# A change to a kernel

A Trainium2 kernel in raw Bass. Each change is traced through the code before it is run; then its result is given, and at the end why.

## The inputs

From the reference program:

~~~python
kernel_name = 'mk_prb_d2_jaxref_r8_1ff470'
~~~

The reference program's inputs, by name, type and shape:

~~~text
L0_attn_x: float32 [32, 256, 128]
L0_attn_Wq: float32 [128, 128]
L0_attn_bq: float32 [128]
L0_attn_Wk: float32 [128, 128]
L0_attn_bk: float32 [128]
L0_attn_Wv: float32 [128, 128]
L0_attn_bv: float32 [128]
L0_attn_Wo: float32 [128, 128]
L0_attn_bo: float32 [128]
L0_attn_g: float32 [16]
L0_attn_Wg1: float32 [64, 128]
L0_attn_bg1: float32 [64]
L0_attn_Wg2: float32 [16, 64]
L0_attn_bg2: float32 [16]
L0_ffn_Wr1: float32 [128, 32]
L0_ffn_br1: float32 [32]
L0_ffn_Wr2: float32 [32, 8]
L0_ffn_br2: float32 [8]
L0_ffn_Ws1: float32 [128, 512]
L0_ffn_bs1: float32 [512]
L0_ffn_Ws2: float32 [512, 128]
L0_ffn_bs2: float32 [128]
L0_ffn_We1: float32 [8, 128, 512]
L0_ffn_be1: float32 [8, 512]
L0_ffn_We2: float32 [8, 512, 128]
L0_ffn_be2: float32 [8, 128]
L1_attn_A_re: float32 [128, 64]
L1_attn_A_im: float32 [128, 64]
L1_attn_log_dt: float32 [128]
L1_attn_C_re: float32 [128, 64]
L1_attn_C_im: float32 [128, 64]
L1_attn_D: float32 [128]
L1_attn_W_out: float32 [128, 256]
L1_attn_b_out: float32 [256]
L1_attn_gamma: float32 [128]
L1_attn_beta: float32 [128]
L1_ffn_attn_nw: float32 [128]
L1_ffn_attn_nb: float32 [128]
L1_ffn_wg: float32 [128, 8]
L1_ffn_inter_w: float32 [8, 128, 512]
L1_ffn_inter_b: float32 [8, 512]
L1_ffn_output_w: float32 [8, 512, 128]
L1_ffn_output_b: float32 [8, 128]
L1_ffn_res_inter_w: float32 [128, 512]
L1_ffn_res_inter_b: float32 [512]
L1_ffn_res_output_w: float32 [512, 128]
L1_ffn_res_output_b: float32 [128]
L1_ffn_res_coef: float32 [128, 2]
~~~

## The kernel

This version passes the check below. Parts that the changes do not touch are left out, as marked.

~~~python
from contextlib import ExitStack, contextmanager
import numpy as np
import concourse.bass as bass
from concourse import mybir
F32 = mybir.dt.float32
F16 = mybir.dt.float16
ALU = mybir.AluOpType
ACT = mybir.ActivationFunctionType
AX = mybir.AxisListType
P = 128
B, T, D = 32, 256, 128
TOKENS = B * T
TILES = TOKENS // P
H, DK = 16, 8
HG = 64
E = 8
EA = E + 1
INTER = 512
KI = INTER // P
CAP = TOKENS // E
R1 = 32
NS = 64
GROUP = 4
GROUPS = TILES // GROUP
GN = GROUP * P
STACK = 4 * DK
VW = 32
PAIRS = H // 2
LOW = 16
CH = 8
LEAD = 3
KPAD = P + T
WCOLS = E + 2
LOT = 256
# ... lines 35 to 41 stand in the diff
P_OUT = P_BIAS + KI
PACK = P_OUT + D
ROW_ID, ROW_DW, ROW_W2, ROW_E1 = D, D + 1, D + 2, D + 3
ROW = D + 4
TINY = 1e-24
NEWTON = 3
ROOT_STEPS = 4 + 3 * NEWTON
EPS = 1e-5
EPS_NW = 1e-12
C_ID, C_TRI, C_JREV, C_LAG, C_MASK = 0, 128, 256, 264, 296
C_COUNT = C_MASK + 128
C_TOKEN = C_COUNT + 72
C_TABLE1 = C_TOKEN + 64
C_END = C_TABLE1 + 32
R_BQKV, R_BOUT, R_GAMMA, R_BETA = 0, 384, 640, 768
R_BO = 896
R_END = R_BO + D
class Chain:
    def __init__(self, engine, sem, first=0):
        self.engine, self.sem, self.first, self.n = engine, sem, first, 0
    def did(self, instruction):
        instruction.then_inc(self.sem, 1)
        self.n += 1
    def settle(self):
        self.engine.wait_ge(self.sem, self.first + self.n)
    def link(self, instruction):
        self.did(instruction)
        self.settle()
@contextmanager
def stage(nc, prefix, names):
    sems = {n: nc.alloc_semaphore(prefix + n) for n in names}
    with nc.Block() as block:
        yield sems, block
    nc.clear_and_free_semaphores(list(sems.values()))
    nc.all_engine_barrier()
def wait_from(engine, sem, value):
    if isinstance(value, int) and value <= 0:
        return
    engine.wait_ge(sem, value)
def staggered(engine, steps, count=GROUPS, buffers=2):
    peeled = 4
    for i in range(peeled):
        for step, lag in steps:
            if i >= lag:
                step(i - lag, (i - lag) % buffers)
    with engine.Fori(0, (count - peeled) // buffers) as r:
        for u in range(buffers):
            for step, lag in steps:
                step(r * buffers + (u + peeled - lag), (u - lag) % buffers)
    for i in range(count, count + max(lag for _, lag in steps)):
        for step, lag in steps:
            if i - lag < count:
                step(i - lag, (i - lag) % buffers)
def build(nc, a, out):
    with ExitStack() as ctx:
        def sb(name, shape, dt=F32):
            return ctx.enter_context(nc.sbuf_tensor(name, shape, dt))
        ps = ctx.enter_context(nc.psum_tensor("ps", [P, 8, 512], F32))
        stream = sb("stream", [P, TILES, D])
        xT = sb("xT", [P, TOKENS])
        cst = sb("cst", [P, C_END])
        rows = sb("rows", [P, R_END])
        ident16 = sb("ident16", [P, P], F16)
        weights = sb("weights", [P, TILES, WCOLS])
        power = sb("power", [P, 2 * GROUP])
        post = sb("post", [P, 1])
        ratio = sb("ratio", [P, TILES])
        pack0 = sb("pack0", [P, PACK])
        rowbuf = sb("rowbuf", [P, TILES, ROW])
        slots = sb("slots", [P, 2, TILES], mybir.dt.int32)
        table = sb("table", [P, LOTS[0]])
        table_int = sb("table_int", [P, LOTS[0]], mybir.dt.int32)
        slot_dram = [nc.dram_tensor(f"slots{i}", [(LOTS[i] * LOT + i * TOKENS), ROW], F32).ap() for i in range(2)]
        y_dram = [nc.dram_tensor(f"y{i}", [3 * TOKENS + LOTS[i] * LOT, D], F32).ap() for i in range(2)]
        kernel_dram = nc.dram_tensor("conv_kernel", [P, KPAD], F32).ap()
        ident = cst[:, C_ID:C_ID + P]
        m = dict(ps=ps, stream=stream, xT=xT, cst=cst, rows=rows, ident=ident, ident16=ident16,
                 weights=weights, power=power, post=post, kernel_dram=kernel_dram, rowbuf=rowbuf,
                 slots=slots, table=table, table_int=table_int, slot_dram=slot_dram, y_dram=y_dram,
                 xn=rowbuf[:, :, 0:D], ratio=ratio, pack0=pack0)
# ... lines 122 to 125 left out
        m["packs_loaded"] = ctx.enter_context(nc.semaphore("packs_loaded"))
# ... lines 127 to 130 left out
        m["packs"] = sb("packs", [P, E, PACK])
        m["y"] = m["packs"][:, :, :].rearrange("p e n -> p (e n)")[:, 0:TILES * D]
# ... lines 133 to 135 left out
        with ExitStack() as layer:
            m["toeplitz"] = layer.enter_context(nc.sbuf_tensor("toeplitz", [P, LEAD, CH, T], F32))
            shared0_and_gate1(nc, a, m)
            middle(nc, a, m, out)
def head(nc, a, m, out):
# ... lines 141 to 152 left out
    with ExitStack() as ctx:
        def sb(name, shape, dt=F32):
            return ctx.enter_context(nc.sbuf_tensor(name, shape, dt))
# ... lines 156 to 175 left out
        sem, block = ctx.enter_context(stage(nc, "k_",
            ("s4_loaded", "cst_loaded", "rows_loaded", "w_loaded", "dt", "args", "expo", "sine", "pair", "pick",
                "dcol", "turned_pair", "copied", "product", "product_out", "zeroed", "cleaned", "blank", "chain",
                "ones", "power", "moments", "rstd", "xn_ready", "turned", "xT_ready", "hidden_ready", "relu_ready",
                "gelu_done", "logits") + tuple(f"x{i}" for i in range(LOADS))))
# ... lines 181 to 192 left out
        def _(sp):
            sp.dma_start(s4[:, :], a["s4"]).then_inc(sem["s4_loaded"], 16)
            for i in range(LOADS):
                some = slice(i * per_load, (i + 1) * per_load)
                sp.dma_start(stream[:, some, :], a["x"].rearrange("(t p) d -> p t d", p=P)[:, some, :])\
# ... lines 198 to 205 left out
            for k in range(SPARE):
# ... lines 207 to 468 left out
def top2(nc, a, m):
    ps, cst = m["ps"], m["cst"]
    logits = ps[:, 4, :].rearrange("p (t e) -> p t e", e=E)
    with ExitStack() as ctx:
        def sb(name, shape, dt=F32):
            return ctx.enter_context(nc.sbuf_tensor(name, shape, dt))
# ... lines 475 to 482 left out
        before = sb("before2", [P, E, TILES])
        lots = sb("lots", [P, 4, E])
        reached = sb("reached", [P, LOTS[0], E])
        sem, block = ctx.enter_context(stage(nc, "t_",
            ("loaded", "args", "expo", "gate", "gated", "mask", "counts", "chain")))
# ... lines 488 to 508 left out
        def _(dve):
# ... lines 510 to 525 left out
            c.did(tt(m["rowbuf"][:, :, ROW_DW], v[3][:, :], v[2][:, :], ALU.subtract))
# ... lines 527 to 549 left out
def attention(nc, a, m):
# ... lines 551 to 553 left out
    with ExitStack() as ctx:
        def sb(name, shape, dt=F32):
            return ctx.enter_context(nc.sbuf_tensor(name, shape, dt))
# ... lines 557 to 567 left out
        on = sb("on", [P, 2, D])
        onT = sb("onT", [P, T])
        sem, block = ctx.enter_context(stage(nc, "a_",
            ("loaded", "v_zero", "v_ready", "qk_projected", "qk_ready", "v_projected", "v_taken", "squared", "summed",
                "norms", "normal", "highs", "stacked", "q_turned", "k_turned", "q_taken", "k_taken", "scores",
                "probs", "pv", "oT_ready", "out_turned", "rsum", "on_ready", "on_turned", "onT_ready", "mixed", "added",
                "scattered")))
# ... lines 575 to 579 left out
        def _(sp):
            sp.dma_start(wqkv[:, :], a["wqkv"]).then_inc(sem["loaded"], 16)
            sp.dma_start(wo[:, :], a["wo"]).then_inc(sem["loaded"], 16)
            sp.dma_start(m["packs"][:, :, :], a["experts0"][:, 0:E, :]).then_inc(m["packs_loaded"], 16)
# ... lines 584 to 729 left out
        def _(pool):
# ... lines 731 to 733 left out
            pool.wait_ge(m["cleared"], 16 * SPARE)
# ... lines 735 to 871 left out
def grouped(nc, a, m, layer):
# ... lines 873 to 876 left out
    with ExitStack() as ctx:
        def sb(name, shape, dt=F32):
            return ctx.enter_context(nc.sbuf_tensor(f"{name}_{layer}", shape, dt))
        packs = m["packs"]
# ... lines 881 to 889 left out
        sem, block = ctx.enter_context(stage(nc, f"r{layer}_",
            ["loaded", "own_ready", "turned", "x_ready", "upped", "hidden_ready", "downed",
                "first_ready", "picked", "weight_ready", "biased", "y_ready", "y_seen", "y_free"]
               + [f"rows{j}" for j in range(UNROLL)] + [f"sent{j}" for j in range(UNROLL)]))
# ... lines 894 to 907 left out
        def _(dve):
            def get_own(t, j):
                dve.wait_ge(sem["downed"], t + 1)
                e = dve.value_load(m["table_int"][0:1, bass.ds(t, 1)], min_val=0, max_val=E - 1)
                dve.tensor_copy(own[:, j, :], packs[:, bass.ds(e, 1), :].rearrange("p e n -> p (e n)"))\
# ... lines 913 to 920 left out
                dve.tensor_tensor(weight[:, j, :], first[:, j, :], rows[:, j, :, ROW_DW], ALU.mult)\
# ... lines 922 to 925 left out
            def take_x(t, j):
# ... lines 927 to 933 left out
                ins.then_inc(sem["x_ready"], 1)
            def put_y(t, j):
# ... lines 936 to 943 left out
                ins.then_inc(sem["y_ready"], 1)
            dve.sem_inc(sem["x_ready"], 2)
            dve.sem_inc(sem["y_ready"], 2)
            dve.sem_inc(sem["weight_ready"], UNROLL)
            dve.wait_ge(sem["loaded"], 16)
            dve.wait_ge(m["packs_loaded"], 16 * (layer + 1))
            staggered(dve, [(get_own, 0), (take_x, 0), (put_y, 2)], lots, UNROLL)
        @block.gpsimd
        def _(pool):
            pool.sem_inc(sem["y_free"], UNROLL)
            def send(t, j):
                pool.wait_ge(sem["y_ready"], t + 3)
                pool.sem_inc(sem["y_seen"], 1)
                for h in range(HALVES):
                    pool.indirect_dma_start(
                        m["y_dram"][layer], bass.IndirectOffsetOnAxis(ap=where[:, j, h:h + 1], axis=0),
                        y[:, j, h, :], None).then_inc(sem[f"sent{j}"], 16)
            def free(t, j):
                pool.wait_ge(sem[f"sent{j}"], t * (16 * HALVES // UNROLL)
# ... lines 963 to 966 left out
        def _(pe):
            pe.sem_inc(sem["downed"], UNROLL)
            pe.sem_inc(sem["upped"], 4)
            def turn(t, j):
                pe.wait_ge(sem[f"rows{j}"], rows_loaded(t, j))
                pe.wait_ge(sem["x_ready"], t + 1)
# ... lines 973 to 975 left out
            def make_hidden(t, j):
                pe.wait_ge(sem["x_ready"], t + 3)
# ... lines 978 to 984 left out
            def make_out(t, j):
                pe.wait_ge(sem["hidden_ready"], t + 3)
                pe.wait_ge(sem["y_ready"], t + 1)
# ... lines 988 to 1007 left out
def shared0_and_gate1(nc, a, m):
    ps, stream, xT, ident, z = m["ps"], m["stream"], m["xT"], m["ident"], m["xn"]
    pack = m["pack0"]
    BUFFERS = 2
    EARLY = 12
    with ExitStack() as ctx:
        def sb(name, shape, dt=F32):
            return ctx.enter_context(nc.sbuf_tensor(name, shape, dt))
# ... lines 1016 to 1024 left out
        sem, block = ctx.enter_context(stage(nc, "e0_",
            ("loaded", "upped", "hidden_ready", "downed", "bias_ready", "summed", "chain", "consumed",
                "raised", "roots", "xn_ready", "z_ready", "turned", "aT_ready", "logits", "kept")
            + tuple(f"routed{u}" for u in range(BUFFERS))))
# ... lines 1029 to 1044 left out
        def _(pool):
            def shift(g):
                pool.wait_ge(sem["kept"], g + 1)
                some = stream[:, tiles(g), :]
                pool.tensor_tensor(some, some, m["rows"][:, R_BETA:R_BETA + D].unsqueeze(1)
# ... lines 1050 to 1061 left out
        def _(pe):
            def make_hidden(g, ks):
                for k in ks:
                    if g:
                        pe.wait_ge(sem["hidden_ready"], (g - 1) * KI + k + 1)
                    pe.matmul(ps[:, k, :], pack[:, P * k:P * k + P], xT[:, columns(g)],
                              start=True, stop=True).then_inc(sem["upped"], 1)
            def make_out(g):
# ... lines 1070 to 1072 left out
                for t in range(GROUP):
                    for k in range(KI):
                        n = P_DOWN + D * k
                        ins = pe.matmul(ps[:, 4, P * t:P * t + P], hidden[:, g % 2, k, P * t:P * t + P],
                                        pack[:, n:n + D], start=(k == 0), stop=(k == KI - 1))
# ... lines 1078 to 1108 left out
        def _(act):
            def activate(g, ks):
                if g >= 2 and 0 in ks:
                    act.wait_ge(sem["downed"], g - 1)
                for k in ks:
                    act.wait_ge(sem["upped"], g * KI + k + 1)
                    act.activation(hidden[:, g % 2, k, :], ps[:, k, :], ACT.Silu,
                                   bias=pack[:, P_BIAS + k:P_BIAS + k + 1]).then_inc(sem["hidden_ready"], 1)
# ... lines 1117 to 1140 left out
        def _(dve):
# ... lines 1142 to 1153 left out
                for k in range(GROUP):
                    ins = ts(xn[:, u, k, :], stream[:, g * GROUP + k, :], mv[:, u, k, 0:1],
                             roots[:, u, 0, k:k + 1], ALU.subtract, ALU.mult)
                ins.then_inc(sem["xn_ready"], 1)
                tt(m["ratio"][:, tiles(g)], spread[:, u, 1, :], roots[:, u, 1, :], ALU.mult)
                dve.wait_ge(sem["xn_ready"], g + 1)
                tt(stream[:, tiles(g), :], stream[:, tiles(g), :], xn[:, u, :, :], ALU.add).then_inc(sem["kept"], 1)
            def take_logits(bank, first, end):
                dve.wait_ge(sem["logits"], end)
                dve.tensor_copy(m["weights"][:, first * GROUP:end * GROUP, 0:E + 2],
                                ps[:, bank, 0:(end - first) * GROUP * (E + 2)].rearrange("p (k e) -> p k e", e=E + 2))
            def add_and_measure(g):
                u = g % 2
                dve.wait_ge(sem["downed"], g + 1)
                tt(result[:, :, :], ps[:, 4, :].rearrange("p (k d) -> p k d", d=D),
                   out_bias[:, :].unsqueeze(1).broadcast_to([P, GROUP, D]), ALU.add).then_inc(sem["summed"], 1)
                dve.wait_ge(sem["summed"], g + 1)
                dve.wait_ge(sem["consumed"], g + 1)
                c.link(tt(stream[:, tiles(g), :], stream[:, tiles(g), :], result[:, :, :], ALU.add))
                for k in range(GROUP):
                    ins = dve.bn_stats(stats[:, k, :], stream[:, g * GROUP + k, :])
                c.link(ins)
                dve.memset(m["post"][:, :], 0.0)
                for k in range(GROUP):
                    ins = dve.bn_aggr(mv[:, u, k, :], stats[:, k, :])
                c.link(ins)
                raised, own = spread[:, u, 0, :], spread[:, u, 1, :]
                c.link(ts(raised, mv[:, u, :, 1], EPS, None, ALU.add))
                c.link(dve.reciprocal(own, raised))
                c.link(tt(own, own, mv[:, u, :, 1], ALU.mult))
                ts(own, own, EPS_NW, None, ALU.add).then_inc(sem["raised"], 1)
            dve.wait_ge(m["pack0_loaded"], 16)
            tt(out_bias[:, :], pack[:, P_OUT:PACK], m["rows"][:, R_BO:R_BO + D], ALU.add)\
                .then_inc(sem["bias_ready"], 1)
            dve.wait_ge(sem["bias_ready"], 1)
            add_routed(0)
            for g in range(GROUPS):
                add_and_measure(g)
                if g + 1 < GROUPS:
                    add_routed(g + 1)
                normalise(g)
            take_logits(7, 0, EARLY)
            take_logits(5, EARLY, GROUPS)
def tile_of(t, k):
    return t[:, bass.ds(k, 1), :].rearrange("p k d -> p (k d)")
def moments(dve, sem, g, source, first, stats, mv, rstd, post, eps):
    for k in range(GROUP):
        ins = dve.bn_stats(stats[:, k, :], tile_of(source, first + k))
    ins.then_inc(sem["stats"], 1)
    dve.wait_ge(sem["stats"], g + 1)
    dve.memset(post[:, :], 0.0)
    for k in range(GROUP):
        ins = dve.bn_aggr(mv[:, k, :], stats[:, k, :])
    ins.then_inc(sem["moments"], 1)
    dve.wait_ge(sem["moments"], g + 1)
    dve.tensor_scalar(rstd, mv[:, :, 1], eps, None, ALU.add).then_inc(sem["raised"], 1)
def inverse_roots(c, x, guess, root):
    dve, bits = c.engine, mybir.dt.int32
    c.link(dve.tensor_scalar(x[:, :], x[:, :], TINY, None, ALU.max))
    c.link(dve.tensor_scalar(guess[:, :].bitcast(bits), x[:, :].bitcast(bits), 1, None, ALU.logical_shift_right))
    c.did(dve.tensor_scalar(root[:, :].bitcast(bits), guess[:, :].bitcast(bits), -1.0, float(0x5f3759df),
                            ALU.mult, ALU.add))
    c.link(dve.tensor_scalar(x[:, :], x[:, :], -0.5, None, ALU.mult))
    for _ in range(NEWTON):
        c.link(dve.tensor_tensor(guess[:, :], root[:, :], root[:, :], ALU.mult))
        c.link(dve.tensor_tensor(guess[:, :], guess[:, :], x[:, :], ALU.mult))
        c.link(dve.scalar_tensor_tensor(root[:, :], guess[:, :], 1.5, root[:, :], ALU.add, ALU.mult))
def inverse_root(pool, sem, g, rstd, power):
    pool.wait_ge(sem["raised"], g + 1)
    pool.tensor_tensor(rstd, rstd, power[:, 0:GROUP], ALU.pow).then_inc(sem["rstd"], 1)
def load_toeplitz(sp, m, q):
    src = bass.AP(m["kernel_dram"].tensor, q * (CH * KPAD), [[1, P], [KPAD, CH], [1, T]])
    sp.dma_start(m["toeplitz"][:, q % LEAD, :, :], src).then_inc(m[f"toeplitz{q % LEAD}"], 16)
def middle(nc, a, m, out):
    ps, stream, xT, ident, rows, cst = m["ps"], m["stream"], m["xT"], m["ident"], m["rows"], m["cst"]
    weights, z0, toeplitz, pack = m["weights"], m["xn"], m["toeplitz"], m["pack0"]
    y = m["y"].rearrange("p (t h) -> p t h", h=D)
    CHUNKS, QUADS = D // CH, CH // 4
    SHARED_OUT = 3
    CONV, TURNED = (4, 5), (6, 7)
# ... lines 1234 to 1240 stand in the diff
        def sb(name, shape, dt=F32):
            return ctx.enter_context(nc.sbuf_tensor(name, shape, dt))
        hidden = sb("h1", [P, 2, KI, GN])
        result = sb("result1", [P, GROUP, D])
        xc = sb("xc", [P, 2, CH, 2, B])
        yb = sb("yb", [P, 2, QUADS, T])
        w_out = sb("w_out", [P, 2 * D])
        nwb = sb("nwb1", [P, 2])
        stats, mv = sb("stats2", [P, GROUP, 6]), sb("mv2", [P, 3, GROUP, 2])
        rstd, offset = sb("rstd2", [P, 3, GROUP]), sb("offset2", [P, 3, GROUP])
        zeros, place1 = sb("zeros4", [P, GROUP]), sb("place1", [P, GROUP])
        token = cst[:, C_TOKEN:C_TOKEN + TILES]
        late = toeplitz[:, :, :, :].rearrange("p b c t -> p (b c t)")
        glu = late[:, 0:3 * GROUP * 2 * D].rearrange("p (u k d) -> p u k d", u=3, d=2 * D)
        n = 3 * GROUP * 2 * D
        z = late[:, n:n + 3 * GN].rearrange("p (u k d) -> p u k d", u=3, d=D)
        yT = late[:, n + 3 * GN:n + 5 * GN].rearrange("p (u n) -> p u n", u=2)
        early = lambda i, e: m["y"][:, 512 * i:512 * i + 64 * e].rearrange("p (t e) -> p t e", e=e)
        gates, mask, place, slot = (early(i, E) for i in range(4))
        before = m["y"][:, 2048:2560].rearrange("p (e t) -> p e t", e=E)
        coef = early(5, 2)
        ones = m["y"][:, 3072:3072 + P]
        v = [m["y"][:, 3584 + 64 * i:3584 + 64 * i + 64] for i in range(4)]
        total = m["y"][:, 4096:4096 + E]
        rows1 = xT[:, 0:ROW_BUFFERS * GROUP * ROW].rearrange("p (u k d) -> p u k d", u=ROW_BUFFERS, d=ROW)
        n = ROW_BUFFERS * GROUP * ROW
        xs = xT[:, n:n + 2 * GN].rearrange("p (u n) -> p u n", u=2)
# ... lines 1268 to 1277 stand in the diff
                "y_turned", "yT_ready", "projected", "biased", "tanh", "gated", "stats", "raised", "rstd", "offset",
                "normal", "scaled", "added", "scattered")))
        tiles = lambda g: slice(g * GROUP, g * GROUP + GROUP)
        @block.sync
        def _(sp):
            sp.dma_start(pack[:, :], a["experts1"][:, E, :]).then_inc(sem["loaded"], 16)
            sp.dma_start(w_out[:, :], a["w_out"]).then_inc(sem["loaded"], 16)
            sp.dma_start(nwb[:, :], a["nwb"]).then_inc(sem["loaded"], 16)
            for q in range(LEAD, CHUNKS):
                sp.wait_ge(sem["convolved"], q - LEAD + 1)
                load_toeplitz(sp, m, q)
            def store(g):
                sp.wait_ge(sem["added"], g + 1)
# ... lines 1291 to 1310 stand in the diff
        @block.gpsimd
        def _(pool):
            def take_chunk(q):
                if q >= 2:
                    pool.wait_ge(sem["convolved"], q - 1)
                for t in range(2):
                    ins = pool.tensor_tensor(
                        xc[:, q % 2, :, t, :], z0[:, t::2, q * CH:q * CH + CH].rearrange("p b c -> p c b"),
                        m["ratio"][:, t::2].unsqueeze(1).broadcast_to([P, CH, B]), ALU.mult)
                ins.then_inc(sem["xc_ready"], 1)
            def scatter(first, n):
                pool.wait_ge(sem["slots"], 1)
                for t in range(first, first + n):
                    scatter_tile(pool, m, 1, t, 0).then_inc(sem["scattered"], 16)
            def root(g):
                u = g % 3
                pool.wait_ge(sem["raised"], g + 1)
                pool.tensor_tensor(rstd[:, u, :], rstd[:, u, :], m["power"][:, 0:GROUP], ALU.pow)\
                    .then_inc(sem["rstd"], 1)
            def add(g):
                pool.wait_ge(sem["scaled"], g + 1)
                pool.wait_ge(sem["evicted"], g + 1)
                some = stream[:, tiles(g), :]
                pool.tensor_tensor(some, some, z[:, g % 3, :, :], ALU.add).then_inc(sem["added"], 1)
            take_chunk(0)
            take_chunk(1)
            for q in range(2, CHUNKS):
                take_chunk(q)
                if q >= CHUNKS - 12:
                    scatter(2 * (q - (CHUNKS - 12)), 2)
            done = 24
            for g in range(GROUPS + 3):
                if 1 <= g <= GROUPS:
                    root(g - 1)
                if g >= 3:
                    add(g - 3)
                if done < TILES:
                    scatter(done, 3)
                    done += 3
                    if done + 3 > TILES:
                        scatter(done, TILES - done)
                        done = TILES
            pool.wait_ge(sem["scattered"], 16 * TILES)
            pool.wait_ge(sem["stored"], 16 * GROUPS)
            for r in range(GROUPS):
                pool.wait_ge(sem["y_ready"], r + 1)
                for k in range(GROUP):
                    pool.indirect_dma_start(
# ... lines 1359 to 1365 stand in the diff
                pe.wait_ge(m[f"toeplitz{q % LEAD}"], 16 * (q // LEAD + 1))
                pe.wait_ge(sem["xc_ready"], q + 1)
                if q >= 2:
                    pe.wait_ge(sem["yb_ready"], q - 1)
                for k in range(QUADS):
                    bank = ps[:, CONV[q % 2], k * T:k * T + T]
                    for r in range(4):
                        pe.matmul(bank[32 * r:32 * r + 32, :], xc[:, q % 2, 4 * k + r, 0, :],
                                  toeplitz[:, q % LEAD, 4 * k + r, :], start=True, stop=False,
                                  tile_position=(0, 32 * r), skip_group_check=True)
                    for r in range(4):
                        ins = pe.matmul(bank[32 * r:32 * r + 32, 0:P], xc[:, q % 2, 4 * k + r, 1, :],
                                        toeplitz[:, q % LEAD, 4 * k + r, P:T], start=False, stop=True,
                                        tile_position=(0, 32 * r), skip_group_check=True)
                ins.then_inc(sem["convolved"], 1)
            def turn(q):
                pe.wait_ge(sem["yb_ready"], q + 1)
                if q < 2:
                    pe.wait_ge(sem["slots"], 1)
                else:
                    pe.wait_ge(sem["placed"], q - 1)
                for t in range(2):
                    for k in range(QUADS):
                        first = (t * QUADS + k) * P
                        ins = pe.transpose(ps[:, TURNED[q % 2], first:first + P], yb[:, q % 2, k, P * t:P * t + P],
                                           ident)
                ins.then_inc(sem["turned"], 1)
            def make_hidden(g):
                r = g - GROUPS
                if g == 0:
# ... lines 1396 to 1402 stand in the diff
                for k in range(KI):
                    n = g * KI + k
                    if n >= 3:
                        pe.wait_ge(sem["hidden_ready"], n - 2)
                    pe.matmul(ps[:, n % 3, :], own[:, P * k:P * k + P], x,
                              start=True, stop=True).then_inc(sem["upped"], 1)
            def make_out(g):
                own = m["packs"][:, (g - GROUPS) // PER, :] if g >= GROUPS else pack
                pe.wait_ge(sem["hidden_ready"], (g + 1) * KI)
                if g:
                    pe.wait_ge(sem["summed"], g)
                for t in range(GROUP):
                    for k in range(KI):
                        n = P_DOWN + D * k
                        ins = pe.matmul(ps[:, SHARED_OUT, P * t:P * t + P], hidden[:, g % 2, k, P * t:P * t + P],
                                        own[:, n:n + D], start=(k == 0), stop=(k == KI - 1))
                ins.then_inc(sem["downed"], 1)
            def turn_rows(r):
                pe.wait_ge(sem[f"rows{r % ROW_BUFFERS}"], 16 * (r // ROW_BUFFERS + 1))
                if r < 2:
                    pe.wait_ge(sem["biased"], GROUPS)
                else:
                    pe.wait_ge(sem["x_ready"], r - 1)
                for k in range(GROUP):
                    ins = pe.transpose(ps[:, ROW_TURN[r % 2], P * k:P * k + P],
                                       rows1[:, r % ROW_BUFFERS, k, 0:D], ident)
                ins.then_inc(sem["rows_turned"], 1)
            def half(i):
                if i == 0:
                    make_hidden(0)
                elif i == 2 * ALL - 1:
                    make_out(ALL - 1)
                elif i % 2:
                    make_hidden((i + 1) // 2)
                    if GROUPS <= (i + 1) // 2 + 1 < ALL:
                        turn_rows((i + 1) // 2 + 1 - GROUPS)
                else:
                    make_out(i // 2 - 1)
            def turn_y(g):
                if g == 0:
                    pe.wait_ge(sem["placed"], CHUNKS)
                if g >= 2:
                    pe.wait_ge(sem["yT_ready"], g - 1)
                for k in range(GROUP):
                    ins = pe.transpose(ps[:, GLU_TURN[g % 2], P * k:P * k + P], y[:, g * GROUP + k, :], ident)
                ins.then_inc(sem["y_turned"], 1)
            def project(g):
                pe.wait_ge(sem["yT_ready"], g + 1)
                if g:
                    pe.wait_ge(sem["biased"], g)
                for k in range(GROUP):
                    ins = pe.matmul(ps[:, GLU[k // 2], (k % 2) * 2 * D:(k % 2) * 2 * D + 2 * D],
                                    yT[:, g % 2, P * k:P * k + P], w_out[:, :], start=True, stop=True)
                ins.then_inc(sem["projected"], 1)
            convolve(0)
            half(0)
            count(pe, m, sem, mask, ones, COUNTS)
            half(1)
            convolve(1)
            half(2)
            for q in range(2, CHUNKS):
                turn(q - 2)
                convolve(q)
                if q % 2:
                    half(3 + q // 2 - 1)
            turn(CHUNKS - 2)
            half(10)
            turn(CHUNKS - 1)
            done = 11
            for g in range(GROUPS):
                turn_y(g)
                half(done)
                done += 1
                project(g)
                if g in (5, 11):
                    half(done)
                    done += 1
            for i in range(done, 2 * ALL):
                half(i)
        @block.scalar
        def _(act):
# ... lines 1484 to 1489 left out
            def activate(g):
                own = m["packs"][:, (g - GROUPS) // PER, :] if g >= GROUPS else pack
# ... lines 1492 to 1503 left out
            def take_yT(g):
                act.wait_ge(sem["y_turned"], g + 1)
# ... lines 1506 to 1538 left out
            done = 11
            for g in range(GROUPS):
                take_yT(g)
                if g >= 1:
                    gate(g - 1)
                half(done)
                done += 1
                if g >= 2:
                    normalise(g - 2)
                if g in (5, 11):
                    half(done)
                    done += 1
            half(done)
            gate(GROUPS - 1)
            normalise(GROUPS - 2)
            normalise(GROUPS - 1)
            for i in range(done + 1, 2 * ALL):
                half(i)
        @block.vector
        def _(dve):
            c = Chain(dve, sem["chain"])
            tt, ts, stt = dve.tensor_tensor, dve.tensor_scalar, dve.scalar_tensor_tensor
            wide = lambda t: t.unsqueeze(2).broadcast_to([P, TILES, E])
            def choose():
                jrev = cst[:, C_JREV:C_JREV + E].unsqueeze(1).broadcast_to([P, TILES, E])
                rowbuf = m["rowbuf"]
                c.did(dve.memset(ones, 1.0))
                softmax_parts(c, dve, (sem["expo"], 1), sem["args"], weights[:, :, 0:E], v[0], gates, v[1])
                softmax_parts(c, dve, (sem["expo"], 2), sem["args"], weights[:, :, E:E + 2], v[2], coef, v[3])
                first_of(c, dve, mask, gates, v[0], v[1], jrev)
                dve.engine_nop().then_inc(sem["mask"], 1)
                c.did(ts(rowbuf[:, :, ROW_E1], v[1], -1.0, float(E), ALU.mult, ALU.add))
                c.did(ts(rowbuf[:, :, ROW_ID], token, float(TOKENS), None, ALU.add))
                c.did(dve.memset(rowbuf[:, :, ROW_W2], 0.0))
                c.did(tt(gates, gates, mask, ALU.mult))
                dve.wait_ge(sem["counts"], 1)
                places(c, dve, ps, ones, before, place, total, COUNTS)
                c.link(tt(slot, mask, place, ALU.mult))
                c.link(dve.tensor_reduce(v[2], slot, AX.X, ALU.add))
                c.link(ts(v[3], v[2], float(CAP), None, ALU.is_lt))
                c.link(stt(v[2], rowbuf[:, :, ROW_E1], float(CAP), v[2], ALU.mult, ALU.add))
                c.link(tt(v[2], v[2], rowbuf[:, :, ROW_ID], ALU.subtract))
                c.link(tt(v[2], v[2], v[3], ALU.mult))
                c.link(tt(v[2], v[2], rowbuf[:, :, ROW_ID], ALU.add))
                c.did(dve.tensor_copy(m["slots"][:, 0, :], v[2]))
                c.did(dve.tensor_copy(m["table"][:, 0:LOTS[1]], cst[:, C_TABLE1:C_TABLE1 + LOTS[1]]))
                c.did(dve.tensor_copy(m["table_int"][:, 0:LOTS[1]], cst[:, C_TABLE1:C_TABLE1 + LOTS[1]]))
                c.link(ts(place, place, float(CAP), None, ALU.is_lt))
                c.link(tt(place, place, wide(coef[:, :, 1]), ALU.mult))
                c.link(tt(gates, gates, place, ALU.mult))
                c.did(dve.tensor_reduce(rowbuf[:, :, ROW_DW], gates, AX.X, ALU.add))
                c.link(dve.tensor_copy(weights[:, :, E], coef[:, :, 0]))
                dve.engine_nop().then_inc(sem["slots"], 1)
            def put_chunk(q):
                dve.wait_ge(sem["turned"], q + 1)
                for t in range(2):
                    half_bank = ps[:, TURNED[q % 2], t * CH * B:(t + 1) * CH * B]
                    ins = dve.tensor_copy(y[:, t::2, q * CH:q * CH + CH].rearrange("p b c -> p c b"),
                                          half_bank.rearrange("p (c b) -> p c b", b=B))
                ins.then_inc(sem["placed"], 1)
            def evict(g):
                dve.wait_ge(sem["downed"], g + 1)
                if g:
                    dve.wait_ge(sem["evicted"], g)
                tt(result[:, :, :], ps[:, SHARED_OUT, :].rearrange("p (k d) -> p k d", d=D),
                   pack[:, P_OUT:PACK].unsqueeze(1).broadcast_to([P, GROUP, D]), ALU.add).then_inc(sem["summed"], 1)
                dve.wait_ge(sem["summed"], g + 1)
                for k in range(GROUP):
                    t = g * GROUP + k
                    ins = stt(stream[:, t, :], result[:, k, :], weights[:, t, E:E + 1], stream[:, t, :],
                              ALU.mult, ALU.add)
                ins.then_inc(sem["evicted"], 1)
            def half(i):
                if i and i % 2 == 0:
                    evict(i // 2 - 1)
            def take_rows(r):
                dve.wait_ge(sem["rows_turned"], r + 1)
                if r >= 2:
                    dve.wait_ge(sem["upped"], (GROUPS + r - 1) * KI)
                if r >= SENDS:
# ... lines 1619 to 1624 stand in the diff
                    .then_inc(sem["x_ready"], 1)
            def put_y(r):
                dve.wait_ge(sem["downed"], GROUPS + r + 1)
                some = routed[:, r % SENDS, :, :]
                tt(some, ps[:, SHARED_OUT, :].rearrange("p (k d) -> p k d", d=D),
                   m["packs"][:, r // PER, P_OUT:PACK].unsqueeze(1).broadcast_to([P, GROUP, D]), ALU.add)\
                    .then_inc(sem["summed"], 1)
# ... lines 1632 to 1638 stand in the diff
                if g >= 3:
                    dve.wait_ge(sem["normal"], g - 2)
                tt(glu[:, g % 3, :, :], ps[:, GLU[0]:GLU[0] + 2, :].rearrange("p k (j d) -> p (k j) d", d=2 * D),
                   rows[:, R_BOUT:R_BOUT + 2 * D].unsqueeze(1).broadcast_to([P, GROUP, 2 * D]), ALU.add)\
                    .then_inc(sem["biased"], 1)
            def gate_and_measure(g):
                u = g % 3
                dve.wait_ge(sem["tanh"], g + 1)
                value = glu[:, u, :, 0:D]
                stt(value, glu[:, u, :, D:2 * D], 1.0, value, ALU.add, ALU.mult).then_inc(sem["gated"], 1)
                dve.wait_ge(sem["gated"], g + 1)
                for k in range(GROUP):
                    ins = dve.bn_stats(stats[:, k, :], glu[:, u, k, 0:D])
                c.link(ins)
                dve.memset(m["post"][:, :], 0.0)
                for k in range(GROUP):
                    ins = dve.bn_aggr(mv[:, u, k, :], stats[:, k, :])
                c.link(ins)
                ts(rstd[:, u, :], mv[:, u, :, 1], 4 * EPS, None, ALU.add).then_inc(sem["raised"], 1)
            def make_offset(g):
                u = g % 3
                dve.wait_ge(sem["rstd"], g + 1)
                c.link(tt(offset[:, u, :], mv[:, u, :, 0], rstd[:, u, :], ALU.mult))
                tt(offset[:, u, :], zeros[:, :], offset[:, u, :], ALU.subtract).then_inc(sem["offset"], 1)
            def scale(g):
                dve.wait_ge(sem["normal"], g + 1)
                tt(z[:, g % 3, :, :], z[:, g % 3, :, :],
                   rows[:, R_GAMMA:R_GAMMA + D].unsqueeze(1).broadcast_to([P, GROUP, D]), ALU.mult)\
                    .then_inc(sem["scaled"], 1)
            c.did(dve.memset(zeros[:, :], 0.0))
            choose()
            dve.wait_ge(sem["loaded"], 48)
            half(2)
            for q in range(2, CHUNKS):
                put_chunk(q - 2)
                if q % 2:
                    half(3 + q // 2 - 1)
            put_chunk(CHUNKS - 2)
            half(10)
            put_chunk(CHUNKS - 1)
            done = 11
            for g in range(GROUPS):
                if g >= 3:
                    scale(g - 3)
                if g >= 1:
                    gate_and_measure(g - 1)
                half(done)
                done += 1
                if g >= 1:
                    make_offset(g - 1)
                add_bias(g)
                if g in (5, 11):
                    half(done)
                    done += 1
            scale(GROUPS - 3)
            gate_and_measure(GROUPS - 1)
            make_offset(GROUPS - 1)
            take_rows(0)
            evict(GROUPS - 2)
            scale(GROUPS - 2)
            scale(GROUPS - 1)
            take_rows(1)
            evict(GROUPS - 1)
            for r in range(GROUPS):
                if r + 2 < GROUPS:
                    take_rows(r + 2)
                put_y(r)
def constants():
    c = np.zeros((P, C_END), np.float32)
    c[:, C_ID:C_ID + P] = np.eye(P)
    c[:, C_TRI:C_TRI + P] = np.triu(np.ones((P, P)), 1)
    c[:, C_JREV:C_JREV + E] = E - np.arange(E)
    down = np.arange(LOW)[::-1]
    c[:, C_LAG:C_LAG + 2 * LOW] = np.concatenate([down, LOW * down])
    c[:, C_COUNT:C_COUNT + LOTS[0]] = np.arange(LOTS[0])
    c[:, C_TOKEN:C_TOKEN + TILES] = np.arange(TILES) * P + np.arange(P)[:, None]
    c[:, C_TABLE1:C_TABLE1 + LOTS[1]] = np.arange(LOTS[1]) * LOT // CAP
    c[:, C_MASK:C_MASK + P] = np.kron(np.eye(8), np.ones((LOW, LOW)))
    return c
def arrange(i):
# ... lines 1719 to 1722 left out
    def pack(up, shared_up, down, shared_down, bias, shared_bias, out, shared_out):
# ... lines 1724 to 1728 left out
    r = {
# ... lines 1730 to 1743 left out
        "experts0": pack(*(f("L0_ffn_" + n) for n in ("We1", "Ws1", "We2", "Ws2", "be1", "bs1", "be2", "bs2"))),
# ... lines 1745 to 1747 left out
        "experts1": pack(*(f("L1_ffn_" + n) for n in ("inter_w", "res_inter_w", "output_w", "res_output_w",
# ... lines 1749 to 1752 left out
def kernel(**inputs):
# ... lines 1754 to 1758 left out
    out = nc.dram_tensor("out", (TOKENS + SPARE * BLANK * P, D), F32, kind="ExternalOutput").ap()
# ... lines 1760 to 1762 left out
~~~

## The check

Each version is built for the chip and then run in the instruction-level simulator with its race detector on. The run must end, and the outputs must be finite and agree with the reference within bounds. A version can fail by a data race, a semaphore race, a deadlock, NaN or inf, wrong values, a read of memory that it has not written, or a refusal by the build. The simulator fills memory that was never written with NaN and refuses most reads of bytes that still belong to an earlier tile. The race detector takes semaphore waits and drains, with what follows from them, as order. Queue order serves between TensorE's matmuls and transposes, except in the row-tile case below; on another engine it does not order a compute instruction's write after an earlier compute instruction's read, whatever the distance. It also counts as data races, when nothing orders them, two engines on one PSUM bank and 32-partition quadrant, reads included; two matmuls from different row tiles of one tiling mode into one bank and quadrant; and two Pool instructions in which different Q7 cores both read or both write the same 16 partitions, the cores being counted from each operand's start partition. A wait on an engine's compute instruction covers its earlier compute instructions. Most reads of SBUF or PSUM bytes last written under another tensor's name are refused, padding included.

## Change 1, to the kernel above

~~~diff
--- before.py
+++ after.py
@@ -35,7 +35,7 @@
 LOTS = (2 * TOKENS // LOT + E, TOKENS // LOT)
 UNROLL = 4
 BLANK = 8
-SPARE = 3
+SPARE = 4
 BLANK_CHUNKS = [(i, k) for i in range(2) for k in range(LOTS[i] * LOT // (BLANK * P))]
 P_DOWN = INTER
 P_BIAS = P_DOWN + KI * D
@@ -1234,7 +1234,7 @@
     GLU_TURN, GLU = (4, 7), (5, 6)
     COUNTS = (6, 7)
     ROW_TURN = (4, 5)
-    ROW_BUFFERS, SENDS = 3, 4
+    ROW_BUFFERS, SENDS = 3, 6
     ALL = 2 * GROUPS
     PER = GROUPS // E
     with ExitStack() as ctx:
@@ -1268,10 +1268,12 @@
         n += 2 * GN
         routed = xT[:, n:n + SENDS * GN].rearrange("p (u k d) -> p u k d", u=SENDS, d=D)
         where = sb("where1", [P, SENDS, GROUP], mybir.dt.int32)
+        share = sb("share1", [P, SENDS, GROUP])
         slots = m["slot_dram"][1][0:TOKENS, :].rearrange("(g p k) d -> g p (k d)", p=P, k=GROUP)
         final = out[0:TOKENS, :].rearrange("(t p) d -> p t d", p=P)
         sem, block = ctx.enter_context(stage(nc, "m_",
             tuple(f"rows{j}" for j in range(ROW_BUFFERS)) + tuple(f"sent{j}" for j in range(SENDS)) +
+            tuple(f"pack{e}" for e in range(E)) +
             ("stored", "rows_turned", "x_ready", "y_biased", "y_ready", "loaded", "xc_ready", "convolved", "yb_ready", "turned", "placed",
                 "upped", "hidden_ready", "downed", "summed", "evicted",
                 "args", "expo", "mask", "counts", "chain", "slots", "zeros",
@@ -1291,20 +1293,23 @@
                 sp.dma_start(final[:, tiles(g), :], stream[:, tiles(g), :]).then_inc(sem["stored"], 16)
             def load_rows(r):
                 if r >= ROW_BUFFERS:
-                    sp.wait_ge(sem["y_ready"], r - ROW_BUFFERS + 1)
+                    sp.wait_ge(sem["x_ready"], r - ROW_BUFFERS + 1)
                 sp.dma_start(rows1[:, r % ROW_BUFFERS, :, :].rearrange("p k d -> p (k d)"), slots[r, :, :])\
                   .then_inc(sem[f"rows{r % ROW_BUFFERS}"], 16)
+            def load_pack(e):
+                sp.dma_start(m["packs"][:, e, :], a["experts1"][:, e, :]).then_inc(sem[f"pack{e}"], 16)
             for g in range(GROUPS - 6):
                 store(g)
-            sp.wait_ge(sem["y_turned"], GROUPS)
-            for e in range(E):
-                sp.dma_start(m["packs"][:, e, :], a["experts1"][:, e, :]).then_inc(m["packs_loaded"], 16)
             sp.wait_ge(sem["scattered"], 16 * TILES)
             sp.wait_ge(sem["upped"], GROUPS // 2 * KI)
             for r in range(ROW_BUFFERS):
                 load_rows(r)
+            sp.wait_ge(sem["y_turned"], GROUPS)
+            load_pack(0)
             for g in range(GROUPS - 6, GROUPS):
                 store(g)
+            for e in range(1, E):
+                load_pack(e)
             for r in range(ROW_BUFFERS, GROUPS):
                 load_rows(r)
             sp.wait_ge(sem["stored"], 16 * GROUPS)
@@ -1359,7 +1364,7 @@
                         out, bass.IndirectOffsetOnAxis(ap=where[:, r % SENDS, k:k + 1], axis=0),
                         routed[:, r % SENDS, k, :], None, compute_op=ALU.add).then_inc(sem[f"sent{r % SENDS}"], 16)
             for j in range(SENDS):
-                pool.wait_ge(sem[f"sent{j}"], 16 * GROUP * (GROUPS // SENDS))
+                pool.wait_ge(sem[f"sent{j}"], 16 * GROUP * len(range(j, GROUPS, SENDS)))
         @block.tensor
         def _(pe):
             def convolve(q):
@@ -1396,7 +1401,7 @@
                     pe.wait_ge(sem["loaded"], 48)
                 if r >= 0:
                     pe.wait_ge(sem["x_ready"], r + 1)
-                    pe.wait_ge(m["packs_loaded"], 16 + 16 * (r // PER + 1))
+                    pe.wait_ge(sem[f"pack{r // PER}"], 16)
                     own, x = m["packs"][:, r // PER, :], xs[:, r % 2, :]
                 else:
                     own, x = pack, xT[:, g * GN:g * GN + GN]
@@ -1619,6 +1624,7 @@
                     dve.wait_ge(sem[f"sent{r % SENDS}"], 16 * GROUP * (r // SENDS))
                 some = rows1[:, r % ROW_BUFFERS, :, :]
                 area = float(BLANK * P * (r // 2 % SPARE))
+                dve.tensor_copy(share[:, r % SENDS, :], some[:, :, ROW_DW])
                 c.link(stt(place1[:, :], some[:, :, ROW_W2], -area, some[:, :, ROW_ID], ALU.mult, ALU.add))
                 ts(where[:, r % SENDS, :], place1[:, :], -float(TOKENS), None, ALU.add)
                 ts(xs[:, r % 2, :], ps[:, ROW_TURN[r % 2], :], nwb[:, 0:1], nwb[:, 1:2], ALU.mult, ALU.add)\
@@ -1632,7 +1638,7 @@
                 dve.wait_ge(sem["summed"], GROUPS + r + 1)
                 for k in range(GROUP):
                     ins = ts(routed[:, r % SENDS, k, :], routed[:, r % SENDS, k, :],
-                             rows1[:, r % ROW_BUFFERS, k, ROW_DW:ROW_DW + 1], None, ALU.mult)
+                             share[:, r % SENDS, k:k + 1], None, ALU.mult)
                 ins.then_inc(sem["y_ready"], 1)
             def add_bias(g):
                 dve.wait_ge(sem["projected"], g + 1)
~~~

### Trace

1. Hunks in order.
- `SPARE` 3→4: size of `out`, the clearing loop in `head`, the count on `cleared`, and `area`.
- `SENDS` 4→6: slots of `routed` (inside `xT`) and `where`, and the semaphores `sent0..5`.
- New tensor `share1` [P, 6, 4] and new semaphores `pack0..7`.
- SP: `load_rows` waits on `x_ready` instead of `y_ready`; pack loads signal `pack{e}`; the first rows load before `y_turned`; pack 0 goes before the last six stores and packs 1..7 after them.
- Pool: the final waits use per-slot counts.
- PE: `make_hidden` waits on `pack{r // PER}`.
- DVE: `take_rows` copies `ROW_DW` into `share`; `put_y` multiplies by `share`.

2. `SPARE`. Does every count follow? `out` has `TOKENS + SPARE * BLANK * P` rows. `head` loops `for k in range(SPARE)`, and Pool waits `16 * SPARE` on `cleared`. The body of the clearing loop is left out. `area` is `1024 * (r // 2 % 4)`, at most 3072, so a blank area of 1024 rows ends at 4096 extra rows, exactly the new size. The fields written in blank rows are left out, but this formula scales with the same constant as the allocation and the clear.

3. Can two accumulating sends to one blank row be in flight together? The Trainium skill, on DMA engines, says that an accumulate reads and writes later with nothing holding the bytes, so a semaphore wait is needed. With GROUPS = 16, lots sharing an area are pairs such as (0,1) and (8,9), at least 7 apart. `take_rows(r)` waits `sent[r % 6] >= 64 * (r // 6)`, so send r-6 has landed before `y_ready` r+1 releases send r. For r = 8, `take_rows(7)` earlier on DVE waited for send 1 and `take_rows(6)` for send 0. The distance 7 exceeds the window of 6, so this closes.

4. Space inside `xT` (8192 columns). `rows1` takes 3·4·132 = 1584, `xs` 1024 up to 2608, and `routed` 6·512 = 3072 up to 5680. It fits. `routed` now covers columns that `make_hidden` reads for g = 5..11. Its first write is `put_y(0)`, after `downed` 17; PE signals that after all shared hidden matmuls. No read remains. The new SBUF amounts to 96 bytes for `share1` and 32 for `where1`, which is small.

5. `share`. Who writes it before it is read? `dve.tensor_copy(share[:, r % SENDS, :], some[:, :, ROW_DW])` has shape [P, 4] on both sides in fp32. Its source is loaded, because DVE waits `rows_turned` r+1 and PE had waited `rows{j}`. The copy has no increment of its own, but the next instruction is `c.link(stt(...))`, whose wait covers the earlier copy, so the scalar read in `put_y(r)` is ordered. The operand `share[:, r % SENDS, k:k + 1]` is a legal fp32 [P, 1] scalar.

6. Reuse of `share`, `where` and `routed`: can `take_rows(6)` overwrite slot 0 while `put_y(0)` still reads it? It first waits `sent0 >= 64`. Those four DMAs were issued after `y_ready` 1, incremented by the last multiply of `put_y(0)`, which covers the earlier ones. The full 64 also covers Pool's DMA reads of `where` and `routed`. At r = 12 the value is 128. Sends of lot 6 cannot add to `sent0` before that 64 is seen, since `y_ready` 7 comes later on DVE. The order holds.

7. `load_rows(r)` now waits `x_ready >= r - 2`. Does a reader of the old row buffer remain? For r = 3 it needs `x_ready` 1, raised by the last instruction of `take_rows(0)`; the `share` copy and the `stt` reading `ROW_W2` and `ROW_ID` come before it. PE's transpose was awaited through `rows_turned`. The one late reader, `put_y`, no longer touches `rows1`. For r = 15 it needs 13, lot 12, the same buffer 0. `rows0` cannot gain its second 16 before PE saw the first, since `x_ready` 1 follows `turn_rows(0)`. Closed.

8. The first row loads ahead of `y_turned`. They write `xT` columns 0..1583, read by groups 0..3. `upped >= 8 * KI` covers groups 0..7, and the slot rows are read after `scattered` reaches 16·64. Both waits still precede the loads.

9. Packs. `m["y"]` aliases `packs` columns 0..8191, and packs 0..7 span 9248, so every pack overlaps `y`. `sp.wait_ge(sem["y_turned"], GROUPS)` still precedes `load_pack(0)` and so all later loads. PE's transposes are the last readers of `y`, which `placed` ordered after its writers. The earlier gate and place tensors there precede the `y` writes.

10. `pack{r // PER}`, PER = 2: r = 0,1 wait `pack0`; r = 14,15 wait `pack7`. Each semaphore has one DMA and value 16, so no other DMA can meet the wait. `make_out` follows its `make_hidden` on PE. DVE's read of the output bias waits `downed`. The ACT body lines in `activate` are left out; no printed wait there needs the old count. `packs_loaded` stays at 16 from layer 0, and the printed layer-1 path no longer waits on it.

11. Is there a cycle in the new SP order? Scattering finishes in Pool's trip g = 12, which needs `add(9)` and nothing that SP still holds back. SP then waits `upped` 32 and loads rows 0..2. After `y_turned` 16 it loads pack 0, then stores 10..15, needing `added` 16. For that, DVE runs `take_rows(0)`, `evict(14)`, the scales, `take_rows(1)`, `evict(15)`. PE half 29 gives `turn_rows(0)`; half 31 runs `make_hidden(16)`, which needs `x_ready` 1 and `pack0`, then `turn_rows(1)`; half 32 runs `make_out(15)`. Pack 0 is issued before the stores, so half 31 proceeds and `evict(15)` frees `add(15)`.

12. Continuing: half 33 needs `x_ready` 2 and still `pack0`, then turns rows 2, already loaded. Half 35 needs `pack1`, issued after the stores, which depend only on halves up to 32. `turn_rows(3)` needs `load_rows(3)`, issued after the packs, whose DMAs have no further wait. On DVE trip r = 4, `take_rows(6)` waits `sent0` 64; `put_y(0)` ran long before, and Pool sends after `stored` 256, which SP has issued by then. No cycle.

13. Final Pool waits: `len(range(j, 16, 6))` is 3 for j = 0..3 and 2 for j = 4,5; 64 times that is 192 or 128, summing to 16 lots of 64. All sends are drained before the semaphores are cleared. `pack0..7` are each waited on by PE. In the stage, 37 names plus 17 make 54 semaphores, against the 256 on the core, of which some are reserved.

14. Weighing: no certain fault appears. The riskiest new access is the early overwrite of `rows1` in `load_rows`, closed by the `share` copy standing before the instruction that increments `x_ready`. The pack-0 placement is the riskiest for a hang, and it is closed by issuing it before the last six stores. The left-out ACT and clearing lines leave some doubt. The forecast is that the check passes.

Verdict before the run: it passes the check (chance of passing: 88 in 100).

### Result

The version passed the check. It also gave the right result on a Trainium2 chip.

## Why change 1 passed

A near version failed with a semaphore race:

~~~text
SemaphoreRace: PE (I-12718) waits for semaphore $106 packs_loaded >= 48, which can be met by SP (I-11074) (incremented it to 48) and also by SP (I-11080) (incremented it to 144): on hardware the wait may pass after either.
~~~

From that version to this one:

~~~diff
--- before.py
+++ after.py
@@ -1274,4 +1274,5 @@
         sem, block = ctx.enter_context(stage(nc, "m_",
             tuple(f"rows{j}" for j in range(ROW_BUFFERS)) + tuple(f"sent{j}" for j in range(SENDS)) +
+            tuple(f"pack{e}" for e in range(E)) +
             ("stored", "rows_turned", "x_ready", "y_biased", "y_ready", "loaded", "xc_ready", "convolved", "yb_ready", "turned", "placed",
                 "upped", "hidden_ready", "downed", "summed", "evicted",
@@ -1297,5 +1298,5 @@
                   .then_inc(sem[f"rows{r % ROW_BUFFERS}"], 16)
             def load_pack(e):
-                sp.dma_start(m["packs"][:, e, :], a["experts1"][:, e, :]).then_inc(m["packs_loaded"], 16)
+                sp.dma_start(m["packs"][:, e, :], a["experts1"][:, e, :]).then_inc(sem[f"pack{e}"], 16)
             for g in range(GROUPS - 6):
                 store(g)
@@ -1401,5 +1402,5 @@
                 if r >= 0:
                     pe.wait_ge(sem["x_ready"], r + 1)
-                    pe.wait_ge(m["packs_loaded"], 16 + 16 * (r // PER + 1))
+                    pe.wait_ge(sem[f"pack{r // PER}"], 16)
                     own, x = m["packs"][:, r // PER, :], xs[:, r % 2, :]
                 else:
~~~

The easiest place to break was the pack counting. `load_pack(0)` is now issued before the last six stores, and packs 1 to 7 come after them, after the first row loads. For r = 2, PE needs only pack 1, while packs 2 to 7 may be in flight.

The near version signalled all of them on `packs_loaded` and waited `16 + 16 * (r // PER + 1)`, which is 48 for r = 2. The message names that wait and the increments to 48 and 144. 144 is 16 from layer 0 plus eight packs, so likely pack 7. The Trainium skill on DMA gives the rule: with two DMAs in flight on one semaphore, a later one's early engine completions can fill the count.

Here `.then_inc(sem[f"pack{e}"], 16)` and `pe.wait_ge(sem[f"pack{r // PER}"], 16)` give each semaphore one DMA, and 16 is its full count.

The passing kernel shared `packs_loaded` too. There all eight packs were issued on SP before any row load, and PE's waits stand behind `x_ready`, hence behind `rows0`. By the skill, a completion increment lands after all earlier writes of its SDMA engine, so that row load likely covered the packs. Moving the row loads first removed that cover.

The trace in hindsight. Step 10 decided it: one DMA per pack semaphore, so no other DMA can meet the wait. It did not note that a shared count would now race, and step 14 ranked `rows1` and a hang above it.

Step 3 is false in "lots sharing an area are pairs such as (0,1) and (8,9), at least 7 apart": lots 0 and 1 share an area and are 1 apart; 7 is the smallest gap between pairs. Lots 0 and 1 can be in flight together, and the blank ids that would keep their rows apart are left out.

Steps 2 and 10 left the clearing loop and the ACT body open. The simulator pass settles them for the check, and the chip run gave the right result.

To carry over. When DMA loads that share a counted semaphore are moved relative to other DMAs of the same queue, check what had completed before each intermediate wait. If later loads can still be in flight there, a semaphore per load makes the wait exact.
